# A change to a kernel

A Trainium2 kernel in raw Bass. Each change is traced through the code before it is run; then its result is given, and at the end why.

## The inputs

From the reference program:

~~~python
kernel_name = 'mk_macaron_d1_jaxref_r8_80d7d2'
~~~

The reference program's inputs, by name, type and shape:

~~~text
L0_attn_x: float32 [8, 1024, 128]
L0_attn_Wq: float32 [128, 128]
L0_attn_bq: float32 [128]
L0_attn_Wk: float32 [128, 128]
L0_attn_bk: float32 [128]
L0_attn_Wv: float32 [128, 128]
L0_attn_bv: float32 [128]
L0_attn_Wp: float32 [128, 128]
L0_attn_bp: float32 [128]
L0_ffn_gate_w: float32 [128, 16]
L0_ffn_gate_b: float32 [16]
L0_ffn_w1: float32 [16, 128, 176]
L0_ffn_b1: float32 [16, 176]
L0_ffn_w3: float32 [16, 128, 176]
L0_ffn_b3: float32 [16, 176]
L0_ffn_w2: float32 [16, 176, 128]
L0_ffn_b2: float32 [16, 128]
L0_ffn_sw1: float32 [128, 352]
L0_ffn_sb1: float32 [352]
L0_ffn_sw3: float32 [128, 352]
L0_ffn_sb3: float32 [352]
L0_ffn_sw2: float32 [352, 128]
L0_ffn_sb2: float32 [128]
~~~

## The kernel

This version passes the check below. Parts that the changes do not touch are left out, as marked.

~~~python
from contextlib import ExitStack, contextmanager
import concourse.bass as bass
from concourse import mybir
F32 = mybir.dt.float32
F32R = mybir.dt.float32r
BF16 = mybir.dt.bfloat16
I32 = mybir.dt.int32
U32 = mybir.dt.uint32
ACT = mybir.ActivationFunctionType
ALU = mybir.AluOpType
AX = mybir.AxisListType.X
ds = bass.ds
P = 128
D = 128
HEAD_DIM = 8
E = 16
INTER = 176
UP = 2 * INTER
SH = 352
GROUPS = 8
GT = 8
TILES = GROUPS * GT
TOKENS = TILES * P
K_TOP = 2
SLOT_TILES = TOKENS * K_TOP // P + E
PAIRS = SLOT_TILES // 2
# ... lines 27 to 29 left out
ROW = D + 2
CHUNK = 4
CHUNKS = TILES // CHUNK
FEAT = [(0, 128), (128, 128), (256, 96)]
A0 = 96
A1 = INTER - A0
EPS = 1e-5
RING = 8
SENT_EARLY = 3
REGION = TOKENS + P
# ... lines 40 to 45 left out
def phase(nc):
    sems = []
    def sem(name):
        sems.append(nc.alloc_semaphore(name=name))
# ... lines 50 to 53 left out
def wait(eng, sem, value):
    if not (isinstance(value, int) and value <= 0):
        eng.wait_ge(sem, value)
def build(nc, x, wq, bq, wk, bk, wv, bv, wp, bp, gate_w, gate_b, w1, b1, w3, b3, w2, b2,
          sw1, sb1, sw3, sb3, sw2, sb2, out, xs_dram, ys_dram, resid, x3, xhat_t):
    top = ExitStack()
    with top:
        def sb(name, shape, dt=F32, ctx=top):
            return ctx.enter_context(nc.sbuf_tensor(name, shape, dt))
        def ps(name, shape, ctx, dt=F32):
            return ctx.enter_context(nc.psum_tensor(name, shape, dt))
        def sem(name):
            return top.enter_context(nc.semaphore(name))
        class W:
# ... lines 68 to 77 stand in the diff
        k.bq = sb("bq_s", [P, 1])
# ... lines 79 to 84 stand in the diff
        k.iota_j = sb("iota_j", [P, 2])
        k.region = sb("region", [P, E])
# ... lines 87 to 103 left out
        for n, src in enumerate((x_v, x3_v)):
            with ExitStack() as ctx:
# ... lines 106 to 110 left out
                                     for m in ("rec", "second"))
                r_.slot = [sb(f"slot{n}{q}", [P, TILES], I32, ctx) for q in range(K_TOP)]
# ... lines 113 to 123 stand in the diff
                attention(nc, k, sb, ps, resid_v, ys_v, x3_v)
        rs = sb("rs", [P, GROUPS, GT, D])
        experts(nc, k, sb, ps, 1, xs_dram, ys_dram, (rs, resid_v))
        combine(nc, sb, rs, ys_v, out_v)
# ... lines 128 to 147 stand in the diff
                     for m, b in enumerate((bk, bv))]
        k.staged.append((k.rawa[r:r + 1, 2 * D:].rearrange("a (t n) -> a t n", t=4),
                         bp.rearrange("(a t n) -> a t n", a=1, t=1).to_broadcast([1, 4, D])))
def setup(nc, k, xs_dram, src, xrow, wq, bq, wk, wv, wp, gate_w, gate_b, sb1, sb3):
    with phase(nc) as sem:
# ... lines 153 to 159 left out
        with nc.Block() as block:
# ... lines 161 to 193 left out
                          allow_small_or_imprecise_dtypes=True)
            @block.vector
# ... lines 196 to 202 stand in the diff
                dve.wait_ge(cleared, 1)
                dve.memset(k.onesr[0:33].bitcast(F32), 1.0)
            @block.scalar
            def _(act):
# ... lines 207 to 219 left out
def norm_and_gate(nc, k, sb, ps, n, src, xrow, r_, xs, xt_v, weights):
    with phase(nc) as sem, ExitStack() as ctx:
# ... lines 222 to 224 left out
        mv, ve = sb(f"a{n}_mv", [P, GT, 2], ctx=ctx), sb(f"a{n}_ve", [P, GT], ctx=ctx)
        rs = [sb(f"a{n}_rs{r}", [P, GT], ctx=ctx) for r in range(2)]
        nm = [sb(f"a{n}_nm{r}", [P, GT], ctx=ctx) for r in range(2)]
        lgt, dev, ex = (sb(f"a{n}_{m}", [P, GT, E], ctx=ctx) for m in ("lgt", "dev", "ex"))
# ... lines 229 to 255 stand in the diff
            for g in (-1, 0, 1):
                step(g, g)
            with eng.Fori(0, 2) as i:
                step(2, 2 * i + 2)
                step(3, 2 * i + 3)
            for g in (6, 7, 8, 9):
# ... lines 262 to 295 stand in the diff
                    if s < 0:
                        if weights:
                            sp.wait_ge(zeroed, 1)
                            load_weights(0, 0)
                            for dst, part in k.staged:
                                sp.dma_start(dst, part).then_inc(staged, 16)
# ... lines 302 to 315 left out
            @block.vector
            def _(dve):
# ... lines 318 to 325 stand in the diff
                    front, top2, place_ = s < 7, 1 <= s < 9, s >= 2
                    h1, h2 = ds((g - 1) * GT, GT), ds((g - 2) * GT, GT)
                    if front:
                        dve.wait_ge(in_ready[r], turn(s + 1, g if isinstance(g, int) else g + 1,
                                                      r))
                        dve.sem_inc(passed, 1)
# ... lines 332 to 334 left out
                        last.then_inc(stats, 1)
                    if place_:
# ... lines 337 to 347 stand in the diff
                        dve.wait_ge(stats, g + 2)
                        dve.sem_inc(passed, 1)
                        for t in range(GT):
                            last = dve.bn_aggr(mv[:, t], st[:, t])
                        last.then_inc(aggr, 1)
                    if place_:
                        dve.wait_ge(placed, g - 1)
# ... lines 355 to 358 left out
                    if front:
                        dve.wait_ge(aggr, g + 2)
                        dve.tensor_scalar(ve[:], mv[:, :, 1], EPS, None, ALU.add
                                          ).then_inc(var, 1)
                    if top2:
                        if s == 1:
# ... lines 365 to 371 stand in the diff
                    if place_:
                        dve.wait_ge(picked, g - 1)
# ... lines 374 to 377 left out
                        dve.tensor_scalar(xrow[:, h2, D + 1:D + 2], r_.rec[:, h2].unsqueeze(2),
                                          0.5, None, ALU.mult).then_inc(weighted, 1)
# ... lines 380 to 404 left out
                    if front:
                        dve.wait_ge(rstd, g + 2)
                        dve.scalar_tensor_tensor(nm[r][:], mv[:, :, 0], -1.0, rs[r][:],
                                                 ALU.mult, ALU.mult).then_inc(nmr, 1)
                    if top2:
                        iota = k.iota_e[:].unsqueeze(1).to_broadcast([P, GT, E])
                        dve.wait_ge(idx_ready, g)
                        for q, oh in enumerate(r_.onehot):
                            last = dve.tensor_tensor(
# ... lines 414 to 424 stand in the diff
                                          r_.onehot[1][:, h1], ALU.add).then_inc(masked, 1)
                        dve.wait_ge(ex_ready, g)
                        dve.reduce_sum(ssum[:], ex[:], AX).then_inc(summed, 1)
                    if weights and s == 9:
                        for m, (raw, h, l) in enumerate(k.halves):
                            dve.wait_ge(shi, m + 1)
                            dve.tensor_tensor(l, raw, h.bitcast(F32), ALU.subtract)
                        dve.wait_ge(shi, len(k.halves) + 1)
# ... lines 433 to 436 left out
            def _(pool):
# ... lines 438 to 442 left out
                for g in range(-1, 10):
                    if g < 7:
                        pool.wait_ge(var, g + 2)
                        wait(pool, xh_ready, g)
                        pool.tensor_tensor(rs[(g + 1) % 2][:], ve[:], k.nhalf[:], ALU.pow
# ... lines 448 to 456 stand in the diff
                        pool.wait_ge(kept[g % 2], 16 * (g // 2))
# ... lines 458 to 463 left out
            def _(act):
# ... lines 465 to 467 left out
                def step(s, g):
# ... lines 469 to 480 left out
                    if s < 7:
                        r = (s + 1) % 2
                        act.wait_ge(nmr, g + 2)
                        wait(act, xpose, g)
                        if s >= 1:
                            act.wait_ge(kept[r], turn(s + 1, g if isinstance(g, int) else g + 1,
                                                      r) - 16)
                        act.sem_inc(passed, 1)
                        xg = xrow[:, ds((g + 1) * GT, GT), 0:D]
                        for t in range(GT):
                            last = act.activation(xh[r][:, t], xg[:, t], ACT.Identity,
# ... lines 492 to 505 stand in the diff
                            act.activation(h, raw, ACT.Copy).then_inc(shi, 1)
                        act.activation(k.bkvp[0:33], k.rawa[:], ACT.Copy).then_inc(shi, 1)
# ... lines 508 to 510 left out
            def _(pe):
                def step(s, g):
                    if 0 <= s < 8:
                        r = s % 2
# ... lines 515 to 534 stand in the diff
                    if s < 7:
                        r = (s + 1) % 2
                        pe.wait_ge(xh_ready, g + 2)
                        wait(pe, xt_ready, g)
# ... lines 539 to 541 left out
                        last.then_inc(xpose, 1)
                steps(pe, step)
def share(nc, k, sb, ps, n, src, xrow, r_, xs, xt_v, resid):
    with phase(nc) as sem, ExitStack() as ctx:
        def t(name, shape, dt=F32):
            return sb(f"r{n}_{name}", shape, dt, ctx)
# ... lines 548 to 550 left out
        which, at = t("which", [P, 2]), t("at", [P, 2])
        words = t("words", [1, WORDS])
        xt_in = [t(f"xt{r}", [P, 512]) for r in range(2)]
        rx = [t(f"rx{r}", [P, CHUNK, D]) for r in range(2)]
        ro = [t(f"ro{r}", [P, CHUNK, D]) for r in range(2)]
# ... lines 556 to 572 stand in the diff
        stored = [sem(f"s{n}_st{r}") for r in range(2)]
        def steps(eng, step, first=-1, after=1):
            for c in range(first, 4):
                step(c, c)
            with eng.Fori(0, 5) as i:
                step(4, 2 * i + 4)
                step(5, 2 * i + 5)
            for c in range(14, CHUNKS + after):
                step(c, c)
        def turn(c, cv, r):
            return 16 * (c // 2 + 1) if isinstance(cv, int) else 8 * (cv - r) + 16
# ... lines 584 to 589 left out
        with nc.Block() as block:
# ... lines 591 to 655 left out
            def _(dve):
# ... lines 657 to 660 left out
                    dve.wait_ge(chain, links[0])
# ... lines 662 to 669 stand in the diff
                link(dve.tensor_scalar(need[:], need[:], 63.5, 1.0 / P, ALU.add, ALU.mult))
                link(dve.tensor_scalar(need[:], need[:], MAGIC, MAGIC, ALU.add, ALU.subtract))
                link(dve.tensor_tensor_scan(ends[:], k.ones_e[:], need[:], 0.0, ALU.mult,
# ... lines 673 to 693 left out
                dve.tensor_copy(k.tile_at[:], p_tab[0:1, 1, 0:SLOT_TILES]).then_inc(tab_done, 1)
                def step(c, cv):
                    for f in range(3):
                        m, mv = 3 * c + f, 3 * cv + f
                        if 0 <= c < CHUNKS:
# ... lines 699 to 714 stand in the diff
                            dve.tensor_tensor(xtl[r][:], xt_in[r][:], xth[r][:].bitcast(F32),
# ... lines 716 to 736 stand in the diff
                act.activation(wtop[:], r_.second[:], ACT.Exp).then_inc(exp2, 1)
                def step(c, cv):
                    for f in range(3):
                        m, mv = 3 * c + f, 3 * cv + f
                        if 0 <= c < CHUNKS:
                            w = FEAT[f][1]
                            act.wait_ge(up_h, mv + 1)
# ... lines 744 to 755 stand in the diff
                                                          else cv + 1, r))
                            wait(act, up, 3 * cv)
                            act.activation(xth[r][:], xt_in[r][:], ACT.Copy).then_inc(hi, 1)
                steps(act, step)
            @block.tensor
            def _(pe):
                def step(c, cv):
                    for f in range(3):
                        m, mv = 3 * c + f, 3 * cv + f
                        if 0 <= c < CHUNKS:
# ... lines 766 to 769 left out
                            for g in range(2):
                                wait(pe, (silu, aa)[g], mv - 1)
                                cols = slice(g * SH + o, g * SH + o + w)
                                parts = ((k.sw13h, xth), (k.sw13h, xtl), (k.sw13l, xth))
                                for q, (w_, x_) in enumerate(parts):
                                    last = pe.matmul(p_hg[(2 * m + g) % 4][0:w], w_[:, cols],
                                                     x_[r][:], start=q == 0, stop=q == 2)
                                last.then_inc((up_h, up)[g], 1)
# ... lines 778 to 795 stand in the diff
                    pe.matmul(p_tab[0:1, m, 0:P], col[:, 0:1], k.ident[:], start=True, stop=True)
                    last = pe.matmul(p_tab[0:1, m, P:SLOT_TILES], col[:, 1:2],
# ... lines 798 to 801 left out
def experts(nc, k, sb, ps, n, xs, ys, beside=None):
    with phase(nc) as sem, ExitStack() as ctx:
        xin = [sb(f"e{n}_x{r}", [P, 2, ROW], ctx=ctx) for r in range(RING)]
        y = [sb(f"e{n}_y{r}", [P, 2, D], ctx=ctx) for r in range(RING)]
        xth = [sb(f"e{n}_xth{r}", [P, 2 * P], F32R, ctx) for r in range(2)]
# ... lines 807 to 821 stand in the diff
        sent = [sem(f"e{n}_sent{r}") for r in range(RING)]
        rows = xs.rearrange("(j p) c -> p j c", p=P)
        LOOPED = (PAIRS - RING) // RING
        TAIL = HEAD + RING * LOOPED
        def steps(eng, step, last):
            for j in range(-1, HEAD):
                step(j, j)
            with eng.Fori(0, LOOPED) as i:
                for u in range(RING):
                    step(HEAD + u, RING * i + (HEAD + u))
            for j in range(TAIL, last):
                step(j, j)
        with nc.Block() as block:
# ... lines 835 to 857 left out
            def _(pool):
# ... lines 859 to 867 left out
                for r in range(RING):
                    pool.wait_ge(sent[r], 32 * (PAIRS // RING))
# ... lines 870 to 901 stand in the diff
            def _(act):
                def step(j, jv):
                    if j < PAIRS - 1:
# ... lines 905 to 911 stand in the diff
                        wait(act, aa, jv - 1)
                        act.activation(sil[r][:], p_u[r][:, :, 0:INTER], ACT.Silu
                                       ).then_inc(silu, 1)
                    if 1 <= j < PAIRS + 1:
# ... lines 916 to 931 stand in the diff
                def load_experts(first, pairs):
                    expert.clear()
                    _, got = nc.values_load_multi_w_load_instructions(
# ... lines 935 to 941 left out
                def step(j, jv):
                    if j < PAIRS - 1:
# ... lines 944 to 951 left out
                        last.then_inc(xpose, 1)
                    if 0 <= j < PAIRS:
                        r = j % 2
                        pe.wait_ge(xlo, jv + 1)
                        wait(pe, aa, jv - 1)
                        for t in range(2):
# ... lines 958 to 965 stand in the diff
                        last.then_inc(up, 1)
# ... lines 967 to 973 stand in the diff
                                last = pe.transpose(p_a[0:A0, q * P:(q + 1) * P],
                                                    a[r][:, t, o:o + A0], k.ident[:])
# ... lines 976 to 993 stand in the diff
                    step(j, j)
# ... lines 995 to 1010 left out
        st, mv = sb("t_st", [P, GT, 6], ctx=ctx), sb("t_mv", [P, GT, 2], ctx=ctx)
# ... lines 1012 to 1024 left out
        def steps(eng, step):
            for g in (-2, -1, 0, 1):
                step(g, g)
            with eng.Fori(0, 2) as i:
                step(2, 2 * i + 2)
                step(3, 2 * i + 3)
            for g in (6, 7, 8):
                step(g, g)
# ... lines 1033 to 1047 left out
                    sp.dma_start(group(x3, gv), tiles(gv)).then_inc(s["stored"], 16)
# ... lines 1049 to 1102 left out
                        dve.sem_inc(s["passed"], 1)
# ... lines 1104 to 1115 left out
                        dve.sem_inc(s["passed"], 1)
# ... lines 1117 to 1238 left out
        half, ysum, stored = sem("c_half"), sem("c_ysum"), sem("c_stored")
# ... lines 1240 to 1264 left out
def kernel(**inputs):
# ... lines 1266 to 1270 left out
    for name in INS:
        a = np.ascontiguousarray(inputs["L0_" + name])
        arrays["in_" + name] = a
        args.append(nc.dram_tensor("in_" + name, a.shape, mybir.dt.from_np(a.dtype),
                                   kind="ExternalInput").ap())
    shape = [GROUPS, GT * P, D]
    args.append(nc.dram_tensor("out", shape, F32, kind="ExternalOutput").ap())
    xs = nc.dram_tensor("xs", [XS_ROWS, ROW], F32).ap()
# ... lines 1279 to 1285 left out
~~~

## The check

Each version is built for the chip and then run in the instruction-level simulator with its race detector on. The run must end, and the outputs must be finite and agree with the reference within bounds. A version can fail by a data race, a semaphore race, a deadlock, NaN or inf, wrong values, a read of memory that it has not written, or a refusal by the build. The simulator fills memory that was never written with NaN and refuses most reads of bytes that still belong to an earlier tile.

## Change 1, to the kernel above

~~~diff
--- before.py
+++ after.py
@@ -68,10 +68,9 @@
             pass
         k = W()
         k.w13h, k.w13l = sb("w13h", [P, E * UP], F32R), sb("w13l", [P, E * UP], F32R)
-        k.w2hl = sb("w2hl", [A0 + 1, 2, E, 2 * D], F32R)
-        k.b13 = sb("b13", [P, E * UP], F32R)
+        k.w2 = sb("w2", [A0 + 1, 2, E, D])
         k.sw13h, k.sw13l = sb("sw13h", [P, 2 * SH], F32R), sb("sw13l", [P, 2 * SH], F32R)
-        k.sw2hl = sb("sw2hl", [P, 3, 2 * D], F32R)
+        k.sw2 = sb("sw2", [P, 3, D])
         k.sb13 = sb("sb13", [P, 2, 3])
         k.wq, k.wkv, k.wp = sb("wq_s", [P, D]), sb("wkv_s", [P, 2 * D]), sb("wp_s", [P, D])
         k.bkvp = sb("bkvp", [P, 6 * D], F32R)
@@ -79,6 +78,7 @@
         k.gw, k.gb = sb("gw_s", [P, E]), sb("gb_s", [P, E])
         k.ident = sb("ident", [P, P])
         k.onesr = sb("onesr", [P, P], F32R)
+        k.minus_mean, k.part = sb("minus_mean", [P, P]), sb("part", [P, P])
         k.tri, k.onesb = sb("tri", [P, P], BF16), sb("onesb", [P, P], BF16)
         k.blockdiag = sb("blockdiag", [P, P])
         k.iota_e, k.ones_e = sb("iota_e", [P, E]), sb("ones_e", [P, E])
@@ -113,11 +113,11 @@
                 r_.base = [sb(f"base{n}{q}", [P, E], ctx=ctx) for q in range(2)]
                 with ExitStack() as staging:
                     if n == 0:
-                        stage_weights(k, sb, staging, bk, bv, bp, sw1, sw3, sw2, sb2)
+                        stage_weights(k, sb, staging, bk, bv, bp, sw1, sw3, sw2, sb2, w2, b2)
                         setup(nc, k, xs_dram, src, xrow, wq, bq, wk, wv, wp, gate_w, gate_b,
                               sb1, sb3)
                     norm_and_gate(nc, k, sb, ps, n, src, xrow, r_, xs_dram, xt_v,
-                                  (w1, b1, w3, b3, w2, b2) if n == 0 else None)
+                                  (w1, b1, w3, b3) if n == 0 else None)
                 share(nc, k, sb, ps, n, src, xrow, r_, xs_dram, xt_v, resid_v)
             if n == 0:
                 experts(nc, k, sb, ps, n, xs_dram, ys_dram)
@@ -128,20 +128,20 @@
 def load_group(eng, src, xrow, g, done):
     eng.dma_start(xrow[:, ds(g * GT, GT), 0:D],
                   src[:, ds(g, 1)].rearrange("p b i d -> p (b i) d")).then_inc(done, 16)
-def stage_weights(k, sb, ctx, bk, bv, bp, sw1, sw3, sw2, sb2):
+def stage_weights(k, sb, ctx, bk, bv, bp, sw1, sw3, sw2, sb2, w2, b2):
     raws13 = sb("raws13", [P, 2 * SH], ctx=ctx)
-    raws2 = sb("raws2", [P, 3, D], ctx=ctx)
     k.rawa = sb("rawa", [33, 6 * D], ctx=ctx)
     k.halves = [
         (raws13[:], k.sw13h[:], k.sw13l[:]),
-        (raws2[:, 0:2], k.sw2hl[:, 0:2, 0:D], k.sw2hl[:, 0:2, D:2 * D]),
-        (raws2[0:97, 2], k.sw2hl[0:97, 2, 0:D], k.sw2hl[0:97, 2, D:2 * D]),
     ]
     k.staged = [
         (raws13[:, 0:SH], sw1), (raws13[:, SH:2 * SH], sw3),
-        (raws2[:, 0:2], sw2[0:256, :].rearrange("(c p) d -> p c d", p=P)),
-        (raws2[0:96, 2], sw2[256:SH, :]),
-        (raws2[96:97, 2], sb2.rearrange("(a n) -> a n", a=1)),
+        (k.sw2[:, 0:2], sw2[0:256, :].rearrange("(c p) d -> p c d", p=P)),
+        (k.sw2[0:96, 2], sw2[256:SH, :]),
+        (k.sw2[96:97, 2], sb2.rearrange("(a n) -> a n", a=1)),
+        (k.w2[0:A0, 0], w2[:, 0:A0, :].rearrange("e k d -> k e d")),
+        (k.w2[2 * A0 - INTER:A0, 1], w2[:, A0:INTER, :].rearrange("e k d -> k e d")),
+        (k.w2[A0:A0 + 1, 0], b2.rearrange("(a e) d -> a e d", a=1)),
     ]
     for r in (0, 32):
         k.staged += [(k.rawa[r:r + 1, m * D:(m + 1) * D], b.rearrange("(a n) -> a n", a=1))
@@ -196,7 +196,8 @@
             def _(dve):
                 dve.memset(k.rawa[:], 0.0)
                 dve.memset(k.onesr[:].bitcast(F32), 0.0).then_inc(cleared, 1)
-                dve.memset(k.b13[:].bitcast(F32), 0.0)
+                dve.memset(k.minus_mean[:], -1.0 / D)
+                dve.memset(k.part[:], 1.0 / D)
                 dve.memset(k.bkvp[:].bitcast(F32), 0.0)
                 for d in range(WORD):
                     dve.memset(k.digits[:, d:d + 1], float(E ** d))
@@ -229,27 +230,26 @@
         m8, i8 = sb(f"a{n}_m8", [P, GT, 8], ctx=ctx), sb(f"a{n}_i8", [P, GT, 8], U32, ctx)
         idx = sb(f"a{n}_idx", [P, GT, 2], ctx=ctx)
         pt = [ps(f"a{n}_pt{r}", [P, GT * P], ctx) for r in range(2)]
-        pl = [ps(f"a{n}_pl{r}", [P, 512], ctx) for r in range(2)]
-        pc = [ps(f"a{n}_pc{r}", [P, 512], ctx) for r in range(2)]
+        pl, pc = (ps(f"a{n}_{m}", [P, 512], ctx) for m in ("pl", "pc"))
         ssum = sb(f"a{n}_ssum", [P, GT], ctx=ctx)
         place = sb(f"a{n}_place", [P, GT, E], ctx=ctx)
         prod = [sb(f"a{n}_prod{q}", [P, GT, E], ctx=ctx) for q in range(K_TOP)]
         at = sb(f"a{n}_at", [P, K_TOP, GT], ctx=ctx)
         if weights:
-            w1, b1, w3, b3, w2, b2 = weights
+            w1, b1, w3, b3 = weights
             raw13 = [sb(f"raw13{r}", [P, 2, UP], ctx=ctx) for r in range(2)]
-            raw2 = [sb(f"raw2{r}", [A0 + 1, 2, 2, D], ctx=ctx) for r in range(2)]
-            rawb = [sb(f"rawb{r}", [33, 2, UP], ctx=ctx) for r in range(2)]
+            rawb = [sb(f"rawb{r}", [P, 2, UP], ctx=ctx) for r in range(2)]
+            pw = ps("pw", [P, 2, 512], ctx)
         in_ready = k.first_in if n == 0 else [sem(f"a{n}_in{r}") for r in range(2)]
         kept = [sem(f"a{n}_kept{r}") for r in range(2)]
         xt_kept = [sem(f"a{n}_xtkept{r}") for r in range(2)]
         w_in = [sem(f"a{n}_win{r}") for r in range(2)]
         names = ("stats", "aggr", "var", "rstd", "nmr", "passed", "xh", "xpose", "xt", "gate",
                  "lgr", "maxed", "found", "idxr", "onehots", "devr", "exr", "summed", "whi",
-                 "blo", "wlo", "zeroed", "masked", "staged", "shi", "counted", "placed",
+                 "based", "wmean", "wsum", "wlo", "zeroed", "masked", "staged", "shi", "counted", "placed",
                  "picked", "at", "slots", "recd", "weighted", "payload", "sent")
         (stats, aggr, var, rstd, nmr, passed, xh_ready, xpose, xt_ready, gate, lg_ready, maxed,
-         found, idx_ready, onehots, dev_ready, ex_ready, summed, whi, blo, wlo, zeroed, masked,
+         found, idx_ready, onehots, dev_ready, ex_ready, summed, whi, based, wmean, wsum, wlo, zeroed, masked,
          staged, shi, counted, placed, picked, at_ready, slots, recd, weighted, payload, sent) = (
             sem(f"a{n}_{s}") for s in names)
         def steps(eng, step):
@@ -262,34 +262,23 @@
                 step(g, g)
         def turn(s, g, r):
             return 16 * (s // 2 + 1) if isinstance(g, int) else 8 * (g - r) + 16
-        def wslices(r, g):
-            es = ds(2 * g, 2)
+        def wslice(r, g):
             w13h, w13l = (w[:, ds(2 * g * UP, 2 * UP)] for w in (k.w13h, k.w13l))
-            out = [(raw13[r][:].rearrange("p e n -> p (e n)"), w13h, w13l)]
-            for c, rows in ((0, A0 + 1), (1, A0)):
-                out.append((raw2[r][0:rows, c], k.w2hl[0:rows, c, es, 0:D],
-                            k.w2hl[0:rows, c, es, D:2 * D]))
-            return out
+            return raw13[r][:].rearrange("p e n -> p (e n)"), w13h, w13l
         with nc.Block() as block:
             @block.sync
             def _(sp):
                 def load_weights(s, g):
                     r, es = s % 2, ds(2 * g, 2)
-                    wait(sp, blo, g - 1)
+                    wait(sp, wmean, g - 1)
                     wait(sp, wlo, g - 1)
                     parts = [
                         (raw13[r][:, :, 0:INTER], w1[es].rearrange("e d n -> d e n")),
                         (raw13[r][:, :, INTER:UP], w3[es].rearrange("e d n -> d e n")),
-                        (raw2[r][0:A0, 0], w2[es, 0:A0, :].rearrange("e k d -> k e d")),
-                        (raw2[r][2 * A0 - INTER:A0, 1],
-                         w2[es, A0:INTER, :].rearrange("e k d -> k e d")),
-                        (raw2[r][A0:A0 + 1, 0], b2[es].rearrange("(a e) d -> a e d", a=1))]
-                    for row in (0, 32):
-                        parts += [
-                            (rawb[r][row:row + 1, :, 0:INTER],
-                             b1[es].rearrange("(a e) n -> a e n", a=1)),
-                            (rawb[r][row:row + 1, :, INTER:UP],
-                             b3[es].rearrange("(a e) n -> a e n", a=1))]
+                        (rawb[r][0:1, :, 0:INTER],
+                         b1[es].rearrange("(a e) n -> a e n", a=1)),
+                        (rawb[r][0:1, :, INTER:UP],
+                         b3[es].rearrange("(a e) n -> a e n", a=1))]
                     for dst, part in parts:
                         sp.dma_start(dst, part).then_inc(w_in[r], 16)
                 def step(s, g):
@@ -318,8 +307,7 @@
                 if weights:
                     for r in range(2):
                         dve.memset(rawb[r][:], 0.0)
-                        last = dve.memset(raw2[r][0:32, 1], 0.0)
-                    last.then_inc(zeroed, 1)
+                    dve.memset(k.w2[0:32, 1], 0.0).then_inc(zeroed, 1)
                 dve.tensor_copy(r_.base[0][:], k.region[:])
                 def step(s, g):
                     r = (s + 1) % 2
@@ -337,11 +325,12 @@
                         base = r_.base[s % 2]
                         dve.wait_ge(counted, g - 1)
                         dve.tensor_tensor(
-                            place[:], pc[s % 2][:, 0:GT * E].rearrange("p (t e) -> p t e", e=E),
+                            place[:], pc[:, 0:GT * E].rearrange("p (t e) -> p t e", e=E),
                             base[:].unsqueeze(1).to_broadcast([P, GT, E]), ALU.add
                             ).then_inc(placed, 1)
                         dve.tensor_tensor(r_.base[(s + 1) % 2][:], base[:],
-                                          pc[s % 2][:, GT * E:(GT + 1) * E], ALU.add)
+                                          pc[:, GT * E:(GT + 1) * E], ALU.add
+                                          ).then_inc(based, 1)
                         dve.wait_ge(summed, g - 1)
                         dve.reciprocal(r_.rec[:, h2], ssum[:]).then_inc(recd, 1)
                     if front:
@@ -365,7 +354,7 @@
                             dve.wait_ge(k.gate_in, 32)
                         dve.wait_ge(gate, g)
                         dve.tensor_tensor(
-                            lgt[:], pl[(s - 1) % 2][:, 0:GT * E].rearrange("p (t e) -> p t e",
+                            lgt[:], pl[:, 0:GT * E].rearrange("p (t e) -> p t e",
                                                                            e=E),
                             k.gb[:].unsqueeze(1).to_broadcast([P, GT, E]), ALU.add
                             ).then_inc(lg_ready, 1)
@@ -414,11 +403,10 @@
                                 oh[:, h1], iota, idx[:, :, q:q + 1].to_broadcast([P, GT, E]),
                                 ALU.is_equal)
                         last.then_inc(onehots, 1)
-                    if weights and top2:
-                        dve.wait_ge(whi, g)
-                        b = k.b13[32:33, ds((g - 1) * 2 * UP, 2 * UP)]
-                        dve.tensor_tensor(b, rawb[(s - 1) % 2][32:33].rearrange(
-                            "p e n -> p (e n)"), b.bitcast(F32), ALU.subtract).then_inc(blo, 1)
+                    if weights and 0 <= s < 8:
+                        dve.wait_ge(wmean, g + 1)
+                        dve.tensor_tensor(raw13[s % 2][:], raw13[s % 2][:], pw[:, :, 0:UP],
+                                          ALU.add).then_inc(wsum, 1)
                     if top2:
                         dve.wait_ge(onehots, g)
                         dve.tensor_tensor(r_.mask[:, h1], r_.onehot[0][:, h1],
@@ -448,9 +436,8 @@
                                            ).then_inc(rstd, 1)
                     if weights and 1 <= g < 9:
                         pool.wait_ge(whi, g)
-                        for raw, h, l in wslices((g - 1) % 2, g - 1):
-                            last = pool.tensor_tensor(l, raw, h.bitcast(F32), ALU.subtract)
-                        last.then_inc(wlo, 1)
+                        raw, h, l = wslice((g - 1) % 2, g - 1)
+                        pool.tensor_tensor(l, raw, h.bitcast(F32), ALU.subtract).then_inc(wlo, 1)
                     if 2 <= g < 9:
                         pool.wait_ge(slots, g - 1)
                         pool.wait_ge(weighted, g - 1)
@@ -492,14 +479,9 @@
                                                   bias=nm[r][:, t:t + 1], scale=rs[r][:, t:t + 1])
                         last.then_inc(xh_ready, 1)
                     if weights and 0 <= s < 8:
-                        r = s % 2
-                        act.wait_ge(w_in[r], 9 * turn(s, g, r))
-                        act.sem_inc(passed, 1)
-                        for raw, h, _l in wslices(r, g):
-                            act.activation(h, raw, ACT.Copy)
-                        act.activation(k.b13[0:33, ds(2 * g * UP, 2 * UP)],
-                                       rawb[r][:].rearrange("p e n -> p (e n)"), ACT.Copy
-                                       ).then_inc(whi, 1)
+                        act.wait_ge(wsum, g + 1)
+                        raw, h, _l = wslice(s % 2, g)
+                        act.activation(h, raw, ACT.Copy).then_inc(whi, 1)
                     if weights and s == 9:
                         act.wait_ge(staged, 16 * len(k.staged))
                         for raw, h, _l in k.halves:
@@ -515,20 +497,29 @@
                         if s == 0:
                             pe.wait_ge(k.gate_in, 32)
                         pe.wait_ge(xt_ready, g + 1)
-                        wait(pe, lg_ready, g - 1)
+                        wait(pe, lg_ready, g)
                         for t in range(GT):
-                            last = pe.matmul(pl[r][:, t * E:(t + 1) * E],
+                            last = pe.matmul(pl[:, t * E:(t + 1) * E],
                                              xt[r][:, t * P:(t + 1) * P], k.gw[:], start=True,
                                              stop=True)
                         last.then_inc(gate, 1)
+                    if weights and 0 <= s < 8:
+                        pe.wait_ge(w_in[s % 2], 4 * turn(s, g, s % 2))
+                        wait(pe, wsum, g)
+                        for e in range(2):
+                            pe.matmul(pw[:, e, 0:UP], k.minus_mean[:], raw13[s % 2][:, e],
+                                      start=True, stop=False)
+                            last = pe.matmul(pw[:, e, 0:UP], k.part[:], rawb[s % 2][:, e],
+                                             start=False, stop=True)
+                        last.then_inc(wmean, 1)
                     if 1 <= s < 9:
-                        r = (s - 1) % 2
                         pe.wait_ge(masked, g)
+                        wait(pe, based, g - 1)
                         m = r_.mask[:, ds((g - 1) * GT, GT)].rearrange("p t e -> p (t e)")
-                        pe.matmul(pc[r][:, 0:GT * E], k.tri[:], m, start=True, stop=False,
+                        pe.matmul(pc[:, 0:GT * E], k.tri[:], m, start=True, stop=False,
                                   skip_group_check=True)
                         for v in range(1, GT + 1):
-                            last = pe.matmul(pc[r][:, v * E:(GT + 1) * E], k.onesb[:],
+                            last = pe.matmul(pc[:, v * E:(GT + 1) * E], k.onesb[:],
                                              m[:, 0:(GT + 1 - v) * E], start=False, stop=v == GT,
                                              skip_group_check=True)
                         last.then_inc(counted, 1)
@@ -556,17 +547,16 @@
         xth = [t(f"xth{r}", [P, 512], F32R) for r in range(2)]
         xtl = [t(f"xtl{r}", [P, 512], F32R) for r in range(2)]
         sil = [t(f"sil{r}", [P, 512]) for r in range(2)]
-        act_f = [t(f"actf{r}", [P, 512]) for r in range(2)]
-        ah, al = (t(s, [P, 3, 512], F32R) for s in ("ah", "al"))
+        gated = [t(f"gated{r}", [P, 3, 512]) for r in range(2)]
         p_hg = [ps(f"r{n}_phg{r}", [P, 512], ctx) for r in range(4)]
-        p_z = [ps(f"r{n}_pz{r}", [P, 2, 512], ctx) for r in range(2)]
-        p_tab = p_z[1]
+        p_z = [ps(f"r{n}_pz{r}", [P, 512], ctx) for r in range(2)]
+        p_tab = ps(f"r{n}_ptab", [P, 2, 512], ctx)
         names = ("chain", "w_ready", "payload", "sent0", "sent1", "exp2", "tab_in", "tab_mm",
                  "tab_done", "padded", "passed")
         (chain, w_ready, payload, sent0, sent1, exp2, tab_in, tab_mm, tab_done, padded, passed) = (
             sem(f"r{n}_{s}") for s in names)
-        names = ("hi", "lo", "up_h", "up", "silu", "aa", "ahi", "alo", "down", "outr", "outh")
-        (hi, lo, up_h, up, silu, aa, ahi, alo, down, outr, outh) = (
+        names = ("hi", "lo", "up_h", "up", "silu", "aa", "down", "outr")
+        (hi, lo, up_h, up, silu, aa, down, outr) = (
             sem(f"s{n}_{s}") for s in names)
         in_ready = [sem(f"s{n}_in{r}") for r in range(2)]
         rx_ready = [sem(f"s{n}_rx{r}") for r in range(2)]
@@ -662,8 +652,8 @@
                 dve.wait_ge(exp2, 1)
                 dve.scalar_tensor_tensor(wsec[:], r_.rec[:], 0.5, wtop[:], ALU.mult, ALU.mult
                                          ).then_inc(w_ready, 1)
-                dve.memset(ah[96:97, 2].bitcast(F32), 1.0)
-                dve.memset(al[96:97, 2].bitcast(F32), 0.0)
+                for r in range(2):
+                    dve.memset(gated[r][96:97, 2], 1.0)
                 full = r_.base[GROUPS % 2]
                 dve.tensor_copy(k.pad_at[:], full[0:1, :])
                 link(dve.tensor_tensor(need[:], full[:], k.region[:], ALU.subtract))
@@ -699,16 +689,11 @@
                             w = FEAT[f][1]
                             dve.wait_ge(silu, mv + 1)
                             dve.wait_ge(up, mv + 1)
-                            wait(dve, alo, mv - 1)
+                            wait(dve, down, mv - 5)
                             dve.scalar_tensor_tensor(
-                                act_f[m % 2][0:w], p_hg[(2 * m + 1) % 4][0:w],
-                                k.sb13[0:w, 1, f:f + 1], sil[m % 2][0:w], ALU.add, ALU.mult).then_inc(aa, 1)
-                        if 1 <= m <= 3 * CHUNKS:
-                            g, w = (f - 1) % 3, FEAT[(f - 1) % 3][1]
-                            dve.wait_ge(ahi, mv)
-                            dve.tensor_tensor(al[0:w, g], act_f[(m - 1) % 2][0:w],
-                                              ah[0:w, g].bitcast(F32), ALU.subtract
-                                              ).then_inc(alo, 1)
+                                gated[c % 2][0:w, f], p_hg[(2 * m + 1) % 4][0:w],
+                                k.sb13[0:w, 1, f:f + 1], sil[m % 2][0:w], ALU.add, ALU.mult
+                                ).then_inc(aa, 1)
                         if f == 1 and c < CHUNKS - 1:
                             r = (c + 1) % 2
                             dve.wait_ge(hi, cv + 2)
@@ -716,21 +701,15 @@
                                               ALU.subtract).then_inc(lo, 1)
                         if f == 2 and 1 <= c <= CHUNKS:
                             r = (c - 1) % 2
-                            z = p_z[r][:].rearrange("p a (i n) -> p (a i) n", n=2 * D)
                             dve.wait_ge(down, 3 * cv)
                             dve.wait_ge(rx_ready[r], turn(c - 1, cv if isinstance(cv, int)
                                                           else cv - 1, r))
-                            dve.scalar_tensor_tensor(rx[r][:], z[:, :, 0:D], 0.5, rx[r][:],
-                                                     ALU.mult, ALU.add).then_inc(outh, 1)
-                        if f == 0 and c >= 2:
-                            r = c % 2
-                            z = p_z[r][:].rearrange("p a (i n) -> p (a i) n", n=2 * D)
-                            dve.wait_ge(outh, cv - 1)
-                            if c >= 4:
-                                dve.wait_ge(stored[r], turn(c - 2, cv if isinstance(cv, int)
-                                                            else cv - 2, r) - 16)
-                            dve.scalar_tensor_tensor(ro[r][:], z[:, :, D:2 * D], 0.5, rx[r][:],
-                                                     ALU.mult, ALU.add).then_inc(outr, 1)
+                            if c >= 3:
+                                dve.wait_ge(stored[r], turn(c - 1, cv if isinstance(cv, int)
+                                                            else cv - 1, r) - 16)
+                            dve.scalar_tensor_tensor(
+                                ro[r][:], p_z[r][:].rearrange("p (i n) -> p i n", n=D), 0.5,
+                                rx[r][:], ALU.mult, ALU.add).then_inc(outr, 1)
                 steps(dve, step, after=2)
             @block.scalar
             def _(act):
@@ -744,12 +723,6 @@
                             wait(act, aa, mv - 1)
                             act.activation(sil[m % 2][0:w], p_hg[2 * m % 4][0:w], ACT.Silu,
                                            bias=k.sb13[0:w, 0, f:f + 1]).then_inc(silu, 1)
-                        if 1 <= m <= 3 * CHUNKS:
-                            g, w = (f - 1) % 3, FEAT[(f - 1) % 3][1]
-                            act.wait_ge(aa, mv)
-                            wait(act, down, mv - 3)
-                            act.activation(ah[0:w, g], act_f[(m - 1) % 2][0:w], ACT.Copy
-                                           ).then_inc(ahi, 1)
                         if f == 1 and c < CHUNKS - 1:
                             r = (c + 1) % 2
                             act.wait_ge(in_ready[r], turn(c + 1, cv if isinstance(cv, int)
@@ -778,18 +751,15 @@
                         if 2 <= m <= 3 * CHUNKS + 1:
                             g = (f - 2) % 3
                             w = 97 if g == 2 else P
-                            pe.wait_ge(alo, mv - 1)
+                            r = (m - 2) // 3 % 2
+                            pe.wait_ge(aa, mv - 1)
                             if g == 0:
-                                wait(pe, outr, cv - 1)
+                                wait(pe, outr, cv - 2)
                             for q in range(CHUNK):
                                 tok = slice(q * P, (q + 1) * P)
-                                z, o = p_z[(m - 2) // 3 % 2][:, q // 2], (q % 2) * 2 * D
-                                pe.matmul(z[:, o:o + 2 * D], ah[0:w, g, tok], k.sw2hl[0:w, g],
-                                          start=g == 0 and q % 2 == 0, stop=False,
-                                          skip_group_check=True)
-                                last = pe.matmul(z[:, o:o + D], al[0:w, g, tok],
-                                                 k.sw2hl[0:w, g, 0:D], start=False, stop=g == 2,
-                                                 skip_group_check=True)
+                                last = pe.matmul(p_z[r][:, tok], gated[r][0:w, g, tok],
+                                                 k.sw2[0:w, g], start=g == 0 and q == 0,
+                                                 stop=g == 2, skip_group_check=True)
                             last.then_inc(down, 1)
                 pe.wait_ge(tab_in, 1)
                 for m, col in enumerate((which, at)):
@@ -807,15 +777,14 @@
         xtl = [sb(f"e{n}_xtl{r}", [P, 2 * P], F32R, ctx) for r in range(2)]
         sil = [sb(f"e{n}_sil{r}", [P, 2, INTER], ctx=ctx) for r in range(2)]
         a = [sb(f"e{n}_a{r}", [P, 2, INTER], ctx=ctx) for r in range(2)]
-        ah = [sb(f"e{n}_ah{r}", [A0 + 1, 512], F32R, ctx) for r in range(2)]
-        al = [sb(f"e{n}_al{r}", [A0 + 1, 512], F32R, ctx) for r in range(2)]
+        at = [sb(f"e{n}_at{r}", [A0 + 1, 512], ctx=ctx) for r in range(2)]
         p_x = ps(f"e{n}_px", [P, 512], ctx)
         p_u = [ps(f"e{n}_pu{r}", [P, 2, 512], ctx) for r in range(2)]
         p_a = ps(f"e{n}_pa", [P, 512], ctx)
-        p_y = ps(f"e{n}_py", [P, 512], ctx)
-        names = ("xpose", "xhi", "xlo", "up", "silu", "aa", "apose", "ahi", "alo", "down", "yhi",
-                 "yy", "passed")
-        (xpose, xhi, xlo, up, silu, aa, apose, ahi, alo, down, yhi, yy, passed) = (
+        p_y = [ps(f"e{n}_py{r}", [P, 512], ctx) for r in range(2)]
+        names = ("xpose", "xhi", "xlo", "up", "silu", "aa", "apose", "turned", "down", "yy",
+                 "passed")
+        (xpose, xhi, xlo, up, silu, aa, apose, turned, down, yy, passed) = (
             sem(f"e{n}_{s}") for s in names)
         brought = sem(f"e{n}_brought")
         x_in = [sem(f"e{n}_in{r}") for r in range(RING)]
@@ -870,32 +839,28 @@
             @block.vector
             def _(dve):
                 for r in range(2):
-                    dve.memset(ah[r][A0:A0 + 1].bitcast(F32), 1.0)
-                    dve.memset(al[r][A0:A0 + 1].bitcast(F32), 0.0)
+                    dve.memset(at[r][A0:A0 + 1], 1.0)
                 def step(j, jv):
                     if j < PAIRS - 1:
                         r = (j + 1) % 2
                         dve.wait_ge(xhi, jv + 2)
-                        dve.tensor_tensor(xtl[r][:], p_x[:, 0:2 * P], xth[r][:].bitcast(F32),
-                                          ALU.subtract).then_inc(xlo, 1)
+                        dve.scalar_tensor_tensor(xtl[r][:], p_x[:, 0:2 * P], 1.0,
+                                                 xth[r][:].bitcast(F32), ALU.add, ALU.subtract
+                                                 ).then_inc(xlo, 1)
                     if 0 <= j < PAIRS:
                         r = j % 2
                         dve.wait_ge(silu, jv + 1)
                         wait(dve, apose, jv - 1)
                         dve.tensor_tensor(a[r][:], p_u[r][:, :, INTER:UP], sil[r][:], ALU.mult
                                           ).then_inc(aa, 1)
-                    if 1 <= j < PAIRS + 1:
-                        r = (j - 1) % 2
-                        dve.wait_ge(ahi, jv)
-                        dve.tensor_tensor(al[r][0:A0], p_a[0:A0], ah[r][0:A0].bitcast(F32),
-                                          ALU.subtract).then_inc(alo, 1)
                     if 2 <= j:
                         s = (j - 2) % RING
-                        dve.wait_ge(yhi, jv - 1)
+                        dve.wait_ge(down, jv - 1)
+                        dve.sem_inc(passed, 1)
                         for t in range(2):
-                            last = dve.scalar_tensor_tensor(
-                                y[s][:, t], p_y[:, t * 2 * D + D:(t + 1) * 2 * D],
-                                xin[s][:, t, D + 1:D + 2], y[s][:, t], ALU.mult, ALU.add)
+                            last = dve.tensor_scalar(
+                                y[s][:, t], p_y[j % 2][:, t * D:(t + 1) * D],
+                                xin[s][:, t, D + 1:D + 2], None, ALU.mult)
                         last.then_inc(yy, 1)
                 steps(dve, step, PAIRS + 2)
             @block.scalar
@@ -905,7 +870,8 @@
                         r = (j + 1) % 2
                         act.wait_ge(xpose, jv + 2)
                         wait(act, up, jv)
-                        act.activation(xth[r][:], p_x[:, 0:2 * P], ACT.Copy).then_inc(xhi, 1)
+                        act.activation(xth[r][:], p_x[:, 0:2 * P], ACT.Copy, bias=1.0
+                                       ).then_inc(xhi, 1)
                     if 0 <= j < PAIRS:
                         r = j % 2
                         act.wait_ge(up, jv + 1)
@@ -916,16 +882,8 @@
                         r = (j - 1) % 2
                         act.wait_ge(apose, jv)
                         wait(act, down, jv - 2)
-                        act.activation(ah[r][0:A0], p_a[0:A0], ACT.Copy).then_inc(ahi, 1)
-                    if 2 <= j:
-                        s = (j - 2) % RING
-                        act.wait_ge(down, jv - 1)
-                        for t in range(2):
-                            last = act.activation(
-                                y[s][:, t], p_y[:, t * 2 * D:t * 2 * D + D], ACT.Copy,
-                                scale=xin[s][:, t, D + 1:D + 2])
-                        last.then_inc(yhi, 1)
-                steps(act, step, PAIRS + 2)
+                        act.activation(at[r][0:A0], p_a[0:A0], ACT.Copy).then_inc(turned, 1)
+                steps(act, step, PAIRS + 1)
             @block.tensor
             def _(pe):
                 expert = {}
@@ -958,8 +916,7 @@
                             cols = ds(expert[j][t] * UP, UP)
                             tok = slice(t * P, (t + 1) * P)
                             o = p_u[r][:, t, 0:UP]
-                            pe.matmul(o, k.onesr[:], k.b13[:, cols], start=True, stop=False)
-                            pe.matmul(o, xth[r][:, tok], k.w13h[:, cols], start=False, stop=False)
+                            pe.matmul(o, xth[r][:, tok], k.w13h[:, cols], start=True, stop=False)
                             pe.matmul(o, xth[r][:, tok], k.w13l[:, cols], start=False, stop=False)
                             last = pe.matmul(o, xtl[r][:, tok], k.w13h[:, cols], start=False,
                                              stop=True)
@@ -967,7 +924,7 @@
                     if 1 <= j < PAIRS + 1:
                         r = (j - 1) % 2
                         pe.wait_ge(aa, jv)
-                        wait(pe, alo, jv - 1)
+                        wait(pe, turned, jv - 1)
                         for t in range(2):
                             for c, o in enumerate((0, A1)):
                                 q = 2 * t + c
@@ -976,18 +933,16 @@
                         last.then_inc(apose, 1)
                     if 2 <= j:
                         r = j % 2
-                        pe.wait_ge(alo, jv - 1)
-                        wait(pe, yy, jv - 2)
+                        pe.wait_ge(turned, jv - 1)
+                        wait(pe, yy, jv - 3)
                         for t in range(2):
                             for c, rows_ in enumerate((A0 + 1, A0)):
                                 q = slice((2 * t + c) * P, (2 * t + c + 1) * P)
-                                w2 = k.w2hl[0:rows_, c, ds(expert[j - 2][t], 1)].rearrange(
+                                w2 = k.w2[0:rows_, c, ds(expert[j - 2][t], 1)].rearrange(
                                     "p e n -> p (e n)")
-                                o = t * 2 * D
-                                pe.matmul(p_y[:, o:o + 2 * D], ah[r][0:rows_, q], w2,
-                                          start=c == 0, stop=False, skip_group_check=True)
-                                last = pe.matmul(p_y[:, o:o + D], al[r][0:rows_, q], w2[:, 0:D],
-                                                 start=False, stop=c == 1, skip_group_check=True)
+                                last = pe.matmul(p_y[r][:, t * D:(t + 1) * D], at[r][0:rows_, q],
+                                                 w2, start=c == 0, stop=c == 1,
+                                                 skip_group_check=True)
                         last.then_inc(down, 1)
                 load_experts(0, list(range(HEAD)))
                 for j in range(-1, HEAD):
~~~

### Trace

1. Hunks in order.
- `build`: `k.w2hl`, `k.b13`, `k.sw2hl` go; fp32 `k.w2`, `k.sw2`, `k.minus_mean`, `k.part` come. `w2`, `b2` move to `stage_weights`.
- `stage_weights`: DMAs go straight into `k.sw2`, `k.w2`; `k.halves` has one entry.
- `setup`: memsets of `minus_mean` (-1/128) and `part` (1/128).
- `norm_and_gate`: `pl`, `pc` single; new PSUM `pw`; `rawb` on 128 partitions; semaphores `based`, `wmean`, `wsum` replace `blo`.
- Sync: four loads per group, waits `wmean`, `wlo`.
- DVE: zeroes `k.w2[0:32, 1]`; `based` increment; `raw13 += pw`.
- Pool, ACT: one hi/lo slice; ACT waits `wsum`.
- PE: `lg_ready` wait `g`; matmuls into `pw`; wait `based`.
- `share`: `gated` replaces `act_f`, `ah`, `al`; `p_z` one bank each; separate `p_tab`; `ahi`, `alo`, `outh` go.
- `experts`: `at` replaces `ah`, `al`; `p_y` doubled; `turned`; +1 added to x; bias matmul removed; ACT loop ends at `PAIRS + 1`.

2. PSUM in `norm_and_gate`. `pt` is `[P, GT * P]` fp32, 4096 B, 2 banks, twice: 4. `pl` 1, `pc` 1, `pw` `[P, 2, 512]` 2. Total 8 banks, which fits; before it was 4+2+2 = 8.

3. PSUM in `share`. `p_hg` 4, `p_z` 1+1, `p_tab` 2: 8, as the old 4+2+2.

4. PSUM in `experts`. `p_x` `[P, 512]` fp32 is 2048 B, 1 bank. `p_u` is two tensors of `[P, 2, 512]`, 4096 B each, 4 banks. `p_a` 1. The two `p_y` take 2. Sum in bytes: 2048+8192+2048+4096 = 16384 B per partition. The Trainium skill, "PSUM — Partial Sum Buffer", gives 8 banks of 2 KiB, 16384 B. It fits exactly. SBUF: `b13` (22528 B) and half of `w2hl` (16384 B) go, far more than is added.

5. Values. After normalisation x has zero mean over D, so centring the weight columns leaves x·W unchanged. `pw` = -colsum(W)/128 + b/128, because `rawb` holds b in row 0 and zeros elsewhere (memset `rawb[r][:]`). W' = W - mean + b/128. (x+1)·W' = x·W + 0 + sum(x)·b/128 + (colsum(W) - colsum(W)) + b = x·W + b. `xth` = round(p_x+1), `xtl` = (p_x+1) - xth: consistent. Padding rows are handled by lines left out. Matmul operands are fp32 on both sides, N = 352 ≤ 512, each `pw[:, e]` in its own bank with `start=True` first.

6. `bias=1.0` with `ACT.Copy`. Is an immediate bias legal on Copy? The Trainium skill, "ScalarE activation tables: per-element evaluation and per-set limits", says Copy gets special operand handling in the back end, without stating it. The passing code used Copy with a pointer `scale` and Identity for a pointer bias; neither settles an immediate bias. This stays an open build risk.

7. `w_in`. Four DMAs of 16 per load: `4 * turn` gives 64 at g=0, 64 at g=1, 128 at g=2, 256 at g=7. In the loop, g=2, r=0: 8·2+16 = 32, times 4 = 128. Matches. Reload of slot r for group g waits `wmean >= g-1` (PE read group g-2's `raw13`, `rawb`) and `wlo >= g-1` (pool read of group g-2, after `whi`, after `wsum`). All readers are covered. The call site for later loads is left out.

8. `pw`. PE group g waits `wsum >= g` before overwriting; DVE waits `wmean >= g+1`. Deadlock? PE step g: waits `xt_ready g+1`, `lg_ready g`, then `wsum g` (DVE step g-1). DVE step g gives `lg_ready` g after `gate >= g`, which PE step g-1 gave. DVE step g then waits `wmean g+1` from PE step g, which lies before PE's `masked` wait; `masked` g comes after it on DVE. No cycle there. ACT step g waits `wsum g+1` after its `xh_ready` increment; `xt_ready g+1` and `ex_ready` come from ACT lines left out (469 to 480), placed before in the step. DVE step g waits `ex_ready g` after `wsum`. The visible order closes.

9. `pl` single. Gate matmul for group g waits `lg_ready >= g`, the DVE read of group g-1 at step g. g=0 skips, g=7 needs 7. Closed.

10. `pc` single. PE step g writes group g-1 after `based >= g-1`. DVE first increments `based` at s=2 (value 1), reading `pc` after `counted >= 1`. PE step 1 skips; step 2 waits 1; step 8 waits 7. `based` rides on the second of the two reads, and the DVE queue is in order. DVE step g gives `based` g-1 needing `counted g-1`: no cycle. `steps` runs s=9, and `place_` is `s >= 2`: at s=9 `counted >= 8`, given at PE step 8.

11. `k.w2`. Memset of rows 0:32 of chunk 1 carries `zeroed`; sync waits `zeroed` before the staged DMA into rows 16:96. `zeroed` is the last of the memsets, also following `rawb`. Row 96 of chunk 0 gets `b2`; chunk 1 is read over rows 0:96 only. ACT waits `staged >= 16 * len(k.staged)` at s=9, so all land inside the phase. `k.sw2[0:97, 2]` is fully written. `minus_mean`, `part` are written in `setup`, an earlier phase.

12. `share`, `gated`. DVE at m writes `gated[c % 2][:, f]`; the last reader was the down matmul of feature m-6, whose increment is number m-5: `wait(dve, down, mv - 5)` matches. PE at m handles feature m-2 and waits `aa >= m-1`. Row 96 memset precedes every `aa` on DVE. `r = (m - 2) // 3 % 2` is static and parity holds in the loop (4, 5 with stride 2). g==0 occurs at f=2, chunk c; `p_z[c%2]` was read for chunk c-2, `outr` value c-1. The new wait is `outr >= cv - 2`.

13. Is `cv - 2` enough? DVE reads chunk c-1 at step c, f=2, so chunk k gives `outr` = k+1, at step k+1. PE at step c, m = 3c+2, overwrites the bank of chunk c-2, needing `outr >= c-1`; the wait covers only chunk c-3. Another chain? PE also waits `aa >= mv - 1` = 3c+1, the increment of feature 3c, at DVE step c, f=0. The read of chunk c-2 sits at DVE step c-1, f=2, earlier in the DVE queue. c=2: `aa >= 7` comes from m=6, after the step-1 read of `p_z[0]`. The Trainium skill, "PSUM — Partial Sum Buffer", states the VectorE queue is strict FIFO; this closes it, through a later instruction's increment.

14. `p_z` accumulation: one `start` at g=0, q=0 clears the bank's bits; other q overwrite, then add. `ro` waits `stored` for chunk c-3: c=3, r=0, 32-16 = 16. `rx` is now read only by the `outr` instruction; the old reload wait also had to cover `outr`; those sync lines (591 to 655) are left out. `outr` now arrives one step earlier. The `sil`/`p_hg` waits on `aa`, `silu` remain.

15. `experts`. `at[r]` copy for pair j-1 waits `down >= j-2` (pair j-3, same slot). Transposes wait `turned >= j-1`, now the sole `p_a` reader. Down for pair j-2 waits `turned j-1` and `yy >= j-3` (pair j-4, same `p_y`). t=1's `start` clears bits after t=0's group finished; data stays. `p_x`: ACT read then DVE read ordered by `xhi`. `y[s]` overwrite: old first writer waited only `down jv-1`; DVE waits the same, and the link to `sent` lies in lines left out.

16. No fault is certain. Riskiest accesses: the `p_z` overwrite with `outr >= cv - 2`, closed by `pe.wait_ge(aa, mv - 1)`, and the immediate bias on Copy. Forecast: it passes.

Verdict before the run: it passes the check (chance of passing: 66 in 100).

### Result

The version passed the check. It also gave the right result on a Trainium2 chip.

## Why change 1 passed

A near version failed with a data race:

~~~text
PsumBankConflict: PSUM bank conflict (core 0): PE WRITE(a0_plc0) and the earlier DVE READ(a0_plc0) both use PSUM bank 4, partitions 0-31, and nothing orders them: the earlier instruction is DVE instruction #104 and engine PE is only synchronized with DVE instructions through #93.
Prior Instruction I-468 : DVE TensorTensor out=[dt.float32@base01_set:[[16, 128], [1, 16]]] in=[dt.float32@base00_set:[[16, 128], [1, 16]], dt.float32@a0_plc0_set+384:[[512, 128], [1, 16]]] op=AluOpType.add 
[cut]
~~~

From that version to this one (the hunks that bear on the fault; 2 others are left out):

~~~diff
--- before.py
+++ after.py
@@ -231,6 +231,5 @@
         idx = sb(f"a{n}_idx", [P, GT, 2], ctx=ctx)
         pt = [ps(f"a{n}_pt{r}", [P, GT * P], ctx) for r in range(2)]
-        plc = [ps(f"a{n}_plc{r}", [P, 2, 256], ctx) for r in range(2)]
-        pl, pc = ([p[:, h] for p in plc] for h in range(2))
+        pl, pc = (ps(f"a{n}_{m}", [P, 512], ctx) for m in ("pl", "pc"))
         ssum = sb(f"a{n}_ssum", [P, GT], ctx=ctx)
         place = sb(f"a{n}_place", [P, GT, E], ctx=ctx)
@@ -327,9 +326,10 @@
                         dve.wait_ge(counted, g - 1)
                         dve.tensor_tensor(
-                            place[:], pc[s % 2][:, 0:GT * E].rearrange("p (t e) -> p t e", e=E),
+                            place[:], pc[:, 0:GT * E].rearrange("p (t e) -> p t e", e=E),
                             base[:].unsqueeze(1).to_broadcast([P, GT, E]), ALU.add
                             ).then_inc(placed, 1)
                         dve.tensor_tensor(r_.base[(s + 1) % 2][:], base[:],
-                                          pc[s % 2][:, GT * E:(GT + 1) * E], ALU.add)
+                                          pc[:, GT * E:(GT + 1) * E], ALU.add
+                                          ).then_inc(based, 1)
                         dve.wait_ge(summed, g - 1)
                         dve.reciprocal(r_.rec[:, h2], ssum[:]).then_inc(recd, 1)
@@ -498,7 +498,7 @@
                             pe.wait_ge(k.gate_in, 32)
                         pe.wait_ge(xt_ready, g + 1)
-                        wait(pe, lg_ready, g - 1)
+                        wait(pe, lg_ready, g)
                         for t in range(GT):
-                            last = pe.matmul(pl[r][:, t * E:(t + 1) * E],
+                            last = pe.matmul(pl[:, t * E:(t + 1) * E],
                                              xt[r][:, t * P:(t + 1) * P], k.gw[:], start=True,
                                              stop=True)
@@ -514,11 +514,11 @@
                         last.then_inc(wmean, 1)
                     if 1 <= s < 9:
-                        r = (s - 1) % 2
                         pe.wait_ge(masked, g)
+                        wait(pe, based, g - 1)
                         m = r_.mask[:, ds((g - 1) * GT, GT)].rearrange("p t e -> p (t e)")
-                        pe.matmul(pc[r][:, 0:GT * E], k.tri[:], m, start=True, stop=False,
+                        pe.matmul(pc[:, 0:GT * E], k.tri[:], m, start=True, stop=False,
                                   skip_group_check=True)
                         for v in range(1, GT + 1):
-                            last = pe.matmul(pc[r][:, v * E:(GT + 1) * E], k.onesb[:],
+                            last = pe.matmul(pc[:, v * E:(GT + 1) * E], k.onesb[:],
                                              m[:, 0:(GT + 1 - v) * E], start=False, stop=v == GT,
                                              skip_group_check=True)
~~~

The tightest place is PSUM in `norm_and_gate`. The new `pw` needs 2 banks, and `pt` holds 4, so `pl` and `pc` have 2 banks where they had 4.

The near version kept double buffering by packing both into one bank, `plc` of `[P, 2, 256]`. The message names the DVE read: the `base` update reading `a0_plc0` at +384, which is 256 for the `pc` half plus `GT * E` = 128. The PE write is named only by tensor. The count matmul into the `pc` half is ordered by `pe.wait_ge(masked, g)`, which DVE gives after that read, so the gate matmul into the `pl` half remains: its visible DVE wait, `wait(pe, lg_ready, g - 1)`, covers DVE step g-1, while that bank's `pc` half is read at DVE step g.

The deciding rule comes from the message and from the Trainium skill, "PSUM — Partial Sum Buffer": two engines on one bank and quadrant must be ordered, even at disjoint columns. In the earlier kernel, separate banks for `pl[r]` and `pc[r]` protected these lines.

This version gives `pl` and `pc` one bank each. `wait(pe, lg_ready, g)` holds each gate write behind the read of the previous group. `wait(pe, based, g - 1)` holds each count write behind the `base` update, the later of the two reads of `pc`, which now carries `.then_inc(based, 1)`. That wait is a second guard, since `pe.wait_ge(masked, g)` already waits on a later instruction of the same DVE step.

The trace in hindsight. The forecast was right. Steps 2, 9 and 10 decided it: 8 banks, one each for `pl` and `pc`, with the `lg_ready` and `based` waits counted correctly. The result settles the doubt of step 6: `bias=1.0` on `ACT.Copy` builds and gave the right result on the chip. The detector raised nothing on the `p_z` overwrite of step 13, ordered through `pe.wait_ge(aa, mv - 1)`. Steps 5, 7, 8, 14 and 15 rested partly on left-out lines and said so. Step 16 ranked `p_z` and the bias as riskiest, while the near version broke on the `pl`/`pc` banks.

To carry over. When a change frees PSUM banks by merging or single-buffering tensors, list every engine access per bank and quadrant, not per column range, and check that each PE write waits, directly or through another engine's waits, on an increment, on a compute instruction or a drain, at or after the last access of each other engine to that bank and quadrant.
